# A change to a kernel

A Trainium2 kernel in raw Bass. Each change is traced through the code before it is run; then its result is given, and at the end why.

## The kernel

This version passes the check below. Parts that the changes do not touch are left out, as marked.

~~~python
import concourse.bass as bass
from concourse import mybir
from contextlib import ExitStack
F32 = mybir.dt.float32
F32R = mybir.dt.float32r
BF16 = mybir.dt.bfloat16
I32 = mybir.dt.int32
U32 = mybir.dt.uint32
ALU = mybir.AluOpType
ACT = mybir.ActivationFunctionType
AX = mybir.AxisListType
P = 128
# ... lines 13 to 56 left out
def hold(eng, sem, value):
    eng.wait_ge(sem, value)
    eng.sem_inc(hold.counts[eng.engine], 1)
def run_batches(loop, half, turns):
    half(0, Turn(1), None, None)
    half(1, Turn(1), Turn(1), None)
    with loop(2, turns + 1) as reg:
        half(0, Turn(reg), Turn(reg, -1), Turn(reg, -1))
        half(1, Turn(reg), Turn(reg), Turn(reg, -1))
    half(0, None, Turn(turns), Turn(turns))
    half(1, None, None, Turn(turns))
def lm_block(nc, tokens, emb, w_qT, w_kT, w_v, pos_enc, ln_w, ln_b, in_wT, conv_w, conv_b, dt_bias, A_log,
# ... lines 69 to 85 left out
    FF = w1.shape[1]
    KF = FF // P
    CAP = 2 * T // NE
    NSLOT = NE * CAP
    JS = CAP // P
    GW = 4 * P
    NG = CAP // GW
# ... lines 93 to 96 left out
    with ExitStack() as ctx:
# ... lines 98 to 106 left out
        w_raw = sb("w_raw", [P, 2, KD * FF])
# ... lines 108 to 110 left out
        staged = w_raw[:, :, :].rearrange("p w n -> p (w n)")
# ... lines 112 to 196 left out
        w_hi = [eb(f"w_hi{q}", [P, 2, KD * FF], F32R) for q in range(2)]
        w_lo = [eb(f"w_lo{q}", [P, 2, KD * FF], F32R) for q in range(2)]
        xe = [eb(f"xe{q}", [P, JS, ROW]) for q in range(2)]
# ... lines 200 to 204 left out
        ye = [eb(f"ye{q}", [P, JS, DM]) for q in range(2)]
        e_now = eb("e_now", [P, 1])
        is_first = [eb(f"is_first{q}", [P, JS]) for q in range(2)]
        wd = [eb(f"wd{q}", [P, JS]) for q in range(2)]
        w_slot = [eb(f"w_slot{q}", [P, JS]) for q in range(2)]
        tok_slot = [eb(f"tok_slot{q}", [P, JS], I32) for q in range(2)]
# ... lines 211 to 217 left out
        hold.counts = {nc.vector.engine: sem("dve_held"), nc.gpsimd.engine: sem("pool_held")}
# ... lines 219 to 265 left out
        w_high = sem("w_high")
        w1_split = sem("w1_split")
        w2_split = sem("w2_split")
        xe_loaded = [dma_signal(f"xe{half_}_loaded", 16) for half_ in range(NG)]
# ... lines 270 to 279 left out
        added = sem("added")
        expert_added = sem("expert_added")
        H_BANKS, Y0, CHUNKS = 4, 4 * NG, KF
        CHUNK = 2 * KD * FF // CHUNKS
# ... lines 284 to 292 left out
        PER_TURN = 2 * NG * KF
# ... lines 294 to 298 left out
        def _(sp):
# ... lines 300 to 325 left out
            sp.dma_start(w_raw[:, 0, :].rearrange("p (k f) -> p k f", k=KD),
                         w1[0:DM, :].rearrange("(k p) f -> p k f", p=P)).then_inc(w_loaded, 16)
            sp.dma_start(w_raw[:, 1, :].rearrange("p (k f) -> p k f", k=KF),
# ... lines 329 to 340 left out
            def load_weights(e):
                sp.wait_ge(w1_split, e)
                sp.wait_ge(w2_split, e)
                sp.dma_start(w_raw[:, 0, :].rearrange("p (k f) -> p k f", k=KD),
                             w1[bass.ds(e * DM, DM), :].rearrange("(k p) f -> p k f", p=P)).then_inc(w_loaded, 16)
                sp.dma_start(w_raw[:, 1, :].rearrange("p (k f) -> p k f", k=KF),
                             w2[bass.ds(e * FF, FF), :].rearrange("(k p) f -> p k f", p=P)).then_inc(w_loaded, 16)
            def load_slots(e, q):
                for half_ in range(NG):
                    sp.dma_start(xe[q][:, half_ * 4:half_ * 4 + 4, :],
                                 slots_dram[bass.ds(e * CAP + half_ * GW, GW), :]
                                 .rearrange("(j p) c -> p j c", p=P)).then_inc(xe_loaded[half_][q], 16)
            for q in range(2):
                load_slots(q, q)
            with sp.Fori(1, NE // 2) as r:
                for q in range(2):
                    e = r * 2 + (q - 1)
                    load_weights(e)
                    sp.wait_ge(xeT_psum, e * NG)
# ... lines 360 to 362 left out
            sp.wait_ge(added, 16 * NE * JS)
            sp.wait_ge(expert_added, 2 + NE)
        @block.gpsimd
        def _(pool):
# ... lines 367 to 408 left out
            def gather_next(r, p):
                hold(pool, x_ready[p], x_ready.before(r, p))
                hold(pool, gathered[p], gathered.before(r, p))
                take_tokens(p, r.value(2 * KD, KD * p))
                hold(pool, idx_ready[p], idx_ready.now(r, p))
# ... lines 414 to 420 left out
            def norm_roots(r, p):
                pool.wait_ge(lnv_ready[p], lnv_ready.now(r, p))
                g.tensor_tensor(lnr[p][:, :, :].rearrange("p a c -> p (a c)"),
                                lnv[p][:, :, :].rearrange("p a c -> p (a c)"),
                                neg_half[:, :], ALU.pow).then_inc(lnr_ready[p], 1)
            def segment_inputs(r, p, c):
                pool.wait_ge(a_ready[p], a_ready.now(r, p))
                for part, a_part in ((seg_hi, a_hi), (seg_lo, a_lo)):
                    ins = g.tensor_tensor(part[p][:, c, :, :], bc(tri[:, :].unsqueeze(1), [P, NH, P]),
                                          bc(a_part[p][:, c, :].unsqueeze(2).bitcast(F32), [P, NH, P]), ALU.mult)
                ins.then_inc(seg_in[p], 1)
            def decayed_x(r, p):
                pool.wait_ge(edec_ready[p], edec_ready.now(r, p))
                pool.wait_ge(xdt_ready[p], xdt_ready.now(r, p, 1))
                g.tensor_tensor(xdec[p][:, :].rearrange("p (h d) -> p h d", h=NH),
                                xdt[p][:, 0, :].rearrange("p (h d) -> p h d", h=NH),
                                bc(edec[p][:, :].unsqueeze(2), [P, NH, HD]), ALU.mult).then_inc(xdec_ready[p], 1)
            def skip_x(r, p, c):
                pool.wait_ge(xs_ready[p], xs_ready.now(r, p, c + 1))
                g.tensor_tensor(xs[p][:, c, :].rearrange("p (h d) -> p h d", h=NH),
                                xs[p][:, c, :].rearrange("p (h d) -> p h d", h=NH),
                                bc(dskip[:, :].unsqueeze(2), [P, NH, HD]), ALU.mult).then_inc(skip_ready[p], 1)
            def decay_scores(r, p):
                pool.wait_ge(decay_ready[p], decay_ready.now(r, p))
                pool.wait_ge(gm_ready[p], gm_ready.now(r, p))
                g.tensor_tensor(seg[p][:, 1, :, :], seg[p][:, 1, :, :], bc(gm[p][:, 1, :].unsqueeze(1), [P, NH, P]),
                                ALU.mult).then_inc(m_ready[1][p], 1)
            def gated_root(r, p):
                pool.wait_ge(msq_ready[p], msq_ready.now(r, p))
                g.tensor_tensor(rms[p][:, :], msq[p][:, :], neg_half[:, 0:KD], ALU.pow).then_inc(rms_ready[p], 1)
            def second_root(r, p):
                pool.wait_ge(lv2_ready[p], lv2_ready.now(r, p))
                g.tensor_tensor(lr2[p][:, :], lv2[p][:, :], neg_half[:, 0:KD], ALU.pow).then_inc(lr2_ready[p], 1)
            def with_bias(r, p):
                pool.wait_ge(hb_stored[p], hb_stored.before(r, p))
                pool.wait_ge(h2_ready[p], h2_ready.now(r, p))
                g.tensor_tensor(hb[p][:, :, :], h2[p][:, :, :], bc(bias_b[:, :].unsqueeze(1), [P, KD, DM]),
                                ALU.add).then_inc(hb_ready[p], 1)
            def scatter_rows(t, p):
                pool.wait_ge(s_fill, 16)
                hold(pool, slot_ready[p], slot_ready.now(t, p))
                for c in range(KD):
                    for k in range(2):
                        g.indirect_dma_start(
                            slots_dram, bass.IndirectOffsetOnAxis(ap=slot[p][:, 2 * c + k:2 * c + k + 1], axis=0),
                            rows[p][:, c, :], None, bounds_check=NSLOT - 1, oob_is_err=False)\
                            .then_inc(scattered[p], 16)
            def free_rows(t, p):
                pool.wait_ge(scattered[p], scattered.now(t, p))
                pool.sem_inc(rows_free[p], 1)
            def half(p, f, b, t):
                q = 1 - p
                if f:
                    norm_roots(f, p)
                if b:
                    decayed_x(b, q)
                    decay_scores(b, q)
                    skip_x(b, q, 0)
                    skip_x(b, q, 1)
                if f:
                    gather_next(f, p)
                if t:
                    with_bias(t, p)
                if f:
                    embed_next(f, p)
                if t:
                    scatter_rows(t, p)
                if b:
                    gated_root(b, q)
                if t:
                    free_rows(t, p)
                if f:
                    segment_inputs(f, p, 0)
                if b:
                    second_root(b, q)
                if f:
                    segment_inputs(f, p, 1)
            run_batches(g.Fori, half, PAIRS)
            for p in range(2):
                pool.wait_ge(gathered[p], gathered.credit * (PAIRS + 1))
            pool.drain().then_inc(part_done, 1)
            pool.wait_ge(part_done, 4)
            pool.sem_inc(expert_added, 2)
            def low_weights(n, q, w, done):
# ... lines 505 to 524 stand in the diff
        def _(act):
            sc = nc.scalar
            act.wait_ge(s_wqk, 1)
            sc.activation(wqk[:, :, :].rearrange("p k n -> p (k n)"), bank[0][0][:, :], ACT.Copy,
                          scale=float(DM) ** -0.5).then_inc(s_wqk, 1)
            act.wait_ge(s_consts, 16 * N_LOADS)
            sc.activation(neg_a[:, :], alog[:, :], ACT.Exp).then_inc(s_nega, 1)
            def copy(dst, src, signal_, func=ACT.Copy, **kw):
                sc.activation(dst, src, func, **kw).then_inc(signal_, 1)
            def flat(t):
                return t.rearrange("p a b -> p (a b)")
            act.sem_inc(ss_ready.sem, ss_ready.credit)
            act.wait_ge(gathered[0], gathered.credit)
            copy(flat(xg[0][:, :, :]), flat(xg[0][:, :, :]), rows_scaled[0], scale=float(DM) ** 0.5)
            def transposed_x(r, p):
                act.wait_ge(ss_ready[p], ss_ready.before(r, p))
                act.wait_ge(xT_psum[p], xT_psum.now(r, p))
                copy(flat(xT[p][:, :, :]), bank[p][3][:, :], xT_ready[p])
            def query_side(r, p):
                act.wait_ge(tT_psum[p], tT_psum.now(r, p))
                copy(flat(tT[p][:, :, :]), bank[p][1][:, :], tT_ready[p])
            def score_exps(r, p):
                act.wait_ge(nmax_ready[p], nmax_ready.now(r, p))
                for c in range(KD):
                    ins = sc.activation(probs[p][:, c, :], bank[p][3][:, c * L:(c + 1) * L], ACT.Exp,
                                        bias=nmax[p][:, c:c + 1], accum_out=rsum[p][:, c:c + 1])
                ins.then_inc(probs_ready[p], 1)
            def scale_rows(r, p):
                q = 1 - p
                act.wait_ge(gathered[q], gathered.before(r, q) if q == 1 else gathered.now(r, q))
                copy(flat(xg[q][:, :, :]), flat(xg[q][:, :, :]), rows_scaled[q], scale=float(DM) ** 0.5)
            def norm_2(t, p):
                act.wait_ge(nm2_ready[p], nm2_ready.now(t, p))
                act.wait_ge(rows_free[p], rows_free.before(t, p))
                for c in range(KD):
                    ins = sc.activation(rows[p][:, c, 0:DM], h2[p][:, c, :], ACT.Identity,
                                        scale=lr2[p][:, c:c + 1], bias=nm2[p][:, c:c + 1])
                ins.then_inc(v2_ready[p], 1)
            def residuals(r, p):
                act.wait_ge(hu_coef[p], hu_coef.now(r, p))
                act.wait_ge(hn_ready[p], hn_ready.now(r, p))
                for c in range(KD):
                    ins = sc.activation(hu[p][:, c, :], bank[p][0][:, c * DM:(c + 1) * DM], ACT.Identity,
                                        scale=hu_s[p][:, c:c + 1], bias=hu_b[p][:, c:c + 1])
                ins.then_inc(hu_ready[p], 1)
            def mixer_input(r, p):
                act.wait_ge(hnT_psum[p], hnT_psum.now(r, p))
                for dst in (hT_hi, hT):
                    for k in range(KD):
                        ins = sc.activation(dst[p][:, k, :], bank[p][1][:, k * L:(k + 1) * L], ACT.Identity,
                                            scale=lnw[:, k:k + 1], bias=lnb[:, k:k + 1])
                ins.then_inc(hT_ready[p], 1)
            def dt_exp(r, p):
                act.wait_ge(dtn_ready[p], dtn_ready.now(r, p))
                copy(flat(dtw[p][:, :, :]), flat(dtn[p][:, :, :]), dtw_ready[p], ACT.Exp)
            def last_tap(r, p, i):
                j = GROUPS[i]
                act.wait_ge(xbc_psum[p], xbc_psum.now(r, p, i + 1))
                for h in range(2):
                    m = 2 * j + h
                    ins = sc.activation(xc[p][:, m, :], bank[p][XBC_BANK[i]][:, h * L:(h + 1) * L], ACT.Identity,
                                        scale=cw[:, m, TAPS - 1:TAPS], bias=cb[:, m:m + 1])
                ins.then_inc(tap_ready[p], 1)
            def tanh_conv(r, p, i):
                j = GROUPS[i]
                act.wait_ge(conv_done[p], conv_done.now(r, p, i + 1))
                copy(th[p][:, j, :], flat(xc[p][:, 2 * j:2 * j + 2, :]), th_ready[p], ACT.Tanh)
            def tanh_z(r, p, c):
                act.wait_ge(z_psum[p], z_psum.now(r, p, c + 1))
                copy(sz[p][:, c, :], bank[p][Z_BANK[c]][:, :], tz_ready[p], ACT.Tanh)
            def state_inputs(r, p):
                act.wait_ge(btg_psum[p], btg_psum.now(r, p))
                sc.activation(bs[p][:, :], bank[p][3][:, 0:NS], ACT.Copy)
                copy(ea[p][:, :], bank[p][3][:, 3 * P:3 * P + NH], bs_ready[p], ACT.Exp)
            def decay(r, p, i):
                act.wait_ge(seg_psum[p], seg_psum.now(r, p, i + 1))
                c, half_ = i // 2, i % 2
                copy(seg[p][:, c, 4 * half_:4 * half_ + 4, :].rearrange("p h l -> p (h l)"),
                     bank[p][SEG_BANK[i]][:, :], decay_ready[p], ACT.Exp)
            def end_decay(r, p):
                act.wait_ge(decay_ready[p], decay_ready.now(r, p, 2))
# ... lines 606 to 626 left out
            def half(p, f, b, t):
# ... lines 628 to 675 left out
            run_batches(sc.Fori, half, PAIRS)
# ... lines 677 to 679 left out
            def high_weights(n, q, m):
                if m == 0:
                    act.wait_ge(w_loaded, n * 32)
                    act.wait_ge(y_psum, n * (2 * NG))
                sc.activation(w_hi[q].rearrange("p w n -> p (w n)")[:, m * CHUNK:(m + 1) * CHUNK],
                              w_raw.rearrange("p w n -> p (w n)")[:, m * CHUNK:(m + 1) * CHUNK], ACT.Copy)\
                    .then_inc(w_high, 1)
            def experts(r, last):
                for g in range(2 * NG):
                    for m in range(KF):
# ... lines 690 to 696 left out
                        if g % NG == NG - 1 and not (last and g // NG):
                            high_weights(r * 2 + g // NG, 1 - g // NG, m)
            for m in range(CHUNKS):
# ... lines 700 to 702 left out
        def _(dve):
# ... lines 704 to 730 left out
            vc.tensor_tensor(w_in_lo[:, :, :], w_in, w_in_hi[:, :, :].bitcast(F32), ALU.subtract)\
# ... lines 732 to 735 left out
            def half(p, f, b, t):
# ... lines 737 to 739 left out
                def norm_stats(ch, p, src, st6, mean_var):
                    for c in range(KD):
                        last = ch.mark(vc.bn_stats(st6[:, c, :], src[:, c, :]))
                    hold(dve, ch.sem, ch.value(last))
                    for c in range(KD):
                        last = ch.mark(vc.bn_aggr(mean_var[:, c, :], st6[:, c, :]))
# ... lines 746 to 763 left out
                def apply_norm_1(r, p):
                    dve.wait_ge(lnr_ready[p], lnr_ready.now(r, p))
                    for c in range(KD):
                        ins = vc.tensor_scalar(hn[p][:, c, :], bank[p][0][:, c * DM:(c + 1) * DM],
                                               mv[p][:, c, 0:1], lnr[p][:, 1, c:c + 1], ALU.subtract, ALU.mult)
# ... lines 769 to 772 left out
                def split_hT(r, p):
                    dve.wait_ge(hT_ready[p], hT_ready.now(r, p))
                    vc.tensor_tensor(hT_lo[p][:, :, :], hT[p][:, :, :], hT_hi[p][:, :, :].bitcast(F32), ALU.subtract)\
# ... lines 776 to 783 left out
                def softplus(r, p, n):
# ... lines 785 to 789 left out
                    elif n <= terms + 9:
                        front.wait(softplus.last)
# ... lines 792 to 815 left out
                    elif n == terms + 9:
                        vc.tensor_tensor(a_lo[p][:, :, :], a_[p][:, :, :], a_hi[p][:, :, :].bitcast(F32), ALU.subtract)\
                            .then_inc(a_ready[p], 1)
                    if n < terms + 9:
                        softplus.last = front.mark(ins)
                def conv(r, p, i):
                    j = GROUPS[i]
                    dve.wait_ge(tap_ready[p], tap_ready.now(r, p, i + 1))
                    done = [None, None]
                    for back in range(1, TAPS):
                        for h in range(2):
                            m = 2 * j + h
                            if done[h]:
                                front.wait(done[h])
# ... lines 830 to 833 left out
                            if back < TAPS - 1:
                                done[h] = front.mark(ins)
# ... lines 836 to 885 left out
                def residual(r, p):
# ... lines 887 to 895 left out
                    hold(dve, h2_ready[p], h2_ready.now(r, p))
# ... lines 897 to 910 left out
                def router_top(t, p):
# ... lines 912 to 916 left out
                    last = routing.mark(vc.tensor_tensor(pr[p][:, :, :], le[p][:, :, :],
                                                    bc(linv[p][:, :].unsqueeze(2), [P, KD, NE]), ALU.mult))
                    hold(dve, routing.sem, routing.value(last))
                    for c in range(KD):
                        last = routing.mark(vc.max(top[p][:, c, :], pr[p][:, c, :]))
                    hold(dve, routing.sem, routing.value(last))
# ... lines 923 to 946 left out
                    vc.scalar_tensor_tensor(out=sl[p][:, :], in0=flat(topf[p][:, :, :]), scalar=float(CAP),
                                            in1=offs[p][:, :], op0=ALU.mult, op1=ALU.add)
                    routing.mark(vc.tensor_scalar(valid[p][:, :], offs[p][:, :], float(CAP), None, ALU.is_lt))
                    routing.wait()
                    routing.mark(vc.scalar_tensor_tensor(out=sl[p][:, :], in0=sl[p][:, :], scalar=-float(NSLOT),
                                                    in1=valid[p][:, :], op0=ALU.add, op1=ALU.mult))
                    routing.wait()
                    vc.tensor_scalar(slot[p][:, :], sl[p][:, :], float(NSLOT), None, ALU.add).then_inc(slot_ready[p], 1)
                def count_choices(p):
                    for c in range(KD):
                        routing.mark(vc.tensor_tensor(oh_sum[:, :], oh_sum[:, :], ohs[p][:, c, :], ALU.add))
                        routing.wait()
                    routing.mark(vc.tensor_scalar(tok_iota[:, :], tok_iota[:, :], float(L), None, ALU.add))
                    routing.wait()
                q = 1 - p
                if f:
                    query_max(f, p)
                if b:
                    gate_conv(b, q, 0)
                if t:
                    norm_2_bias(t, p)
                if b:
                    gate_conv(b, q, 1)
                if f:
                    scale_v(f, p)
                if b:
                    gate_conv(b, q, 2)
                    gate_z(b, q, 0)
                    mask_scores(b, q)
                    gate_z(b, q, 1)
                if f:
                    norm_1(f, p)
                if b:
                    times_dt(b, q, 0)
                    decay_scores(b, q, 0)
                if f:
                    apply_norm_1(f, p)
                if t:
                    router_in(t, p)
                if b:
                    times_dt(b, q, 1)
                if t:
                    router_top(t, p)
                if b:
                    gated_y(b, q, 0)
                if f:
                    dt_in(f, p)
                    split_hT(f, p)
                    for n in range(5):
                        softplus(f, p, n)
                if b:
                    gated_y(b, q, 1)
                if t:
                    slots_of(t, p)
                    count_choices(p)
                if f:
                    conv(f, p, 0)
                if b:
                    mean_square(b, q)
                if f:
                    conv(f, p, 1)
                    conv(f, p, 2)
                if b:
                    residual(b, q)
                if f:
                    front.close()
                if b:
                    back.close()
                if t:
                    routing.close()
            run_batches(vc.Fori, half, PAIRS)
            dve.drain().then_inc(part_done, 1)
            dve.wait_ge(part_done, 4)
            dve.sem_inc(xe_split, 1)
            dve.sem_inc(hlo_ready, 2)
            dve.sem_inc(ye_ready, 2)
            prep.mark(vc.memset(e_now[:, :], 0.0))
            prep.wait()
            for m in range(CHUNKS // 2):
                dve.wait_ge(w_high, m + 1)
                at = slice(m * CHUNK, (m + 1) * CHUNK)
                ins = vc.tensor_tensor(w_lo[0][:, 0, at], w_raw[:, 0, at], w_hi[0][:, 0, at].bitcast(F32), ALU.subtract)
            ins.then_inc(w1_split, 1)
            def experts(r, last):
                def slot_infos(e, q):
                    ch = Chain(dve, moe_chain_sem, MOE_LINKS, e, q)
                    for loaded in xe_loaded:
                        dve.wait_ge(loaded[q], loaded.now(e, q))
                    dve.wait_ge(expert_added, e.value(2, q - 1))
                    vc.tensor_tensor(wd[q][:, :], xe[q][:, :, C_W0], xe[q][:, :, C_W0 + 1], ALU.subtract)
                    ch.mark(vc.tensor_scalar(is_first[q][:, :], xe[q][:, :, C_E0], e_now[:, :], None, ALU.is_equal))
                    ch.wait()
                    ch.mark(vc.tensor_tensor(wd[q][:, :], wd[q][:, :], is_first[q][:, :], ALU.mult))
                    ch.wait()
                    vc.tensor_tensor(w_slot[q][:, :], wd[q][:, :], xe[q][:, :, C_W0 + 1], ALU.add)
                    vc.tensor_scalar(e_now[:, :], e_now[:, :], 1.0, None, ALU.add)
                    ch.mark(vc.tensor_copy(tok_slot[q][:, :], xe[q][:, :, C_TOK].bitcast(I32)))
                    hold(dve, ch.sem, ch.value(ch.count))
                    dve.sem_inc(slot_info, 1)
                    ch.close()
                def split_x(g):
                    dve.wait_ge(xeT_psum, r * (2 * NG) + (g + 1 - 2 * NG))
                    for k in range(KD):
                        vc.tensor_copy(xe_hi[g % 2][:, k, :], x_bank[k][:, :]).then_inc(x_half, 1)
                    for k in range(KD):
                        dve.wait_ge(x_half, r * (2 * NG * KD) + (g * KD + k + 1 - 2 * NG * KD))
                        ins = vc.tensor_tensor(xe_lo[g % 2][:, k, :], x_bank[k][:, :], xe_hi[g % 2][:, k, :].bitcast(F32),
                                               ALU.subtract)
                    ins.then_inc(xe_split, 1)
                def split_h(g):
                    for m in range(KF):
                        i = KF * g + m
                        dve.wait_ge(hhi_ready, r * PER_TURN + (H_BANKS + i + 1 - PER_TURN))
                        vc.tensor_tensor(h_lo[:, m, :], hf[m % 2][:, :], h_hi[:, m, :].bitcast(F32), ALU.subtract)\
                            .then_inc(hlo_ready, 1)
                def weigh(g):
                    q, half = g // NG, g % NG
                    for b in range(2):
                        j = 4 * half + 2 * b
                        dve.wait_ge(y_psum, r * (4 * NG) + (Y0 + 2 * g + b + 1 - 4 * NG))
                        vc.tensor_tensor(ye[q][:, j:j + 2, :], y_bank[b][:, :].rearrange("p (j d) -> p j d", j=2),
                                         bc(w_slot[q][:, j:j + 2].unsqueeze(2), [P, 2, DM]), ALU.mult)\
                            .then_inc(ye_ready, 1)
                if last is None:
                    split_x(0)
                    slot_infos(Turn(1), 0)
                    return
                for g in range(2 * NG):
                    split_h(g)
                    if not (last and g + 1 == 2 * NG):
                        split_x(g + 1)
                    weigh(g)
                    if g + 1 == NG:
                        slot_infos(Turn(r), 1)
                    if g + 1 == 2 * NG and not last:
                        slot_infos(Turn(r, 1), 0)
            experts(1, None)
            run_experts(vc.Fori, experts)
        @block.tensor
        def _(pe):
            te = nc.tensor
            pe.wait_ge(s_early, 16 * N_EARLY)
            pe.wait_ge(s_masks, 1)
            for m in range(KD):
                for k in range(KD):
                    ins = te.matmul(bank[0][0][:, m * DM:(m + 1) * DM], wqk_in[:, 0, k, m * P:(m + 1) * P],
                                    wqk_in[:, 1, k, :], start=(k == 0), stop=(k == KD - 1))
            ins.then_inc(s_wqk, 1)
            pe.wait_ge(s_wqk, 2)
            def transposes(p, b, srcs):
                for n, src in enumerate(srcs):
                    ins = te.transpose(bank[p][b][:, n * P:(n + 1) * P], src, ident[:, :])
                return ins
            def half(p, f, b, t):
                def to_xT(r, p):
                    pe.wait_ge(x_ready[p], x_ready.before(r, p))
                    transposes(p, 3, [x[p][:, c, k * P:(k + 1) * P] for k in range(KD) for c in range(KD)])\
                        .then_inc(xT_psum[p], 1)
                def query_side(r, p):
                    pe.wait_ge(xT_ready[p], xT_ready.now(r, p))
                    for m in range(KD):
                        for k in range(KD):
                            ins = te.matmul(bank[p][1][:, m * L:(m + 1) * L], wqk[:, k, m * P:(m + 1) * P],
                                            xT[p][:, k, :], start=(k == 0), stop=(k == KD - 1))
                    ins.then_inc(tT_psum[p], 1)
                def values(r, p):
                    for c in range(KD):
                        for k in range(KD):
                            ins = te.matmul(bank[p][2][:, c * DM:(c + 1) * DM], xT[p][:, k, c * P:(c + 1) * P],
                                            wv[:, k, :], start=(k == 0), stop=(k == KD - 1))
                    ins.then_inc(v_psum[p], 1)
                def scores(r, p):
                    pe.wait_ge(tT_ready[p], tT_ready.now(r, p))
                    for c in range(KD):
                        for k in range(KD):
                            ins = te.matmul(bank[p][3][:, c * L:(c + 1) * L], xT[p][:, k, c * P:(c + 1) * P],
                                            tT[p][:, k, :], start=(k == 0), stop=(k == KD - 1))
                    ins.then_inc(st_psum[p], 1)
                def attend(r, p):
                    pe.wait_ge(v_ready[p], v_ready.now(r, p))
                    pe.wait_ge(h2_ready[p], h2_ready.before(r, p))
                    for c in range(KD):
                        for k in range(KD):
                            ins = te.matmul(bank[p][0][:, c * DM:(c + 1) * DM], probs[p][:, k, c * P:(c + 1) * P],
                                            v[p][:, k, :], start=(k == 0), stop=(k == KD - 1))
                    ins.then_inc(o_psum[p], 1)
                def to_hT(r, p):
                    pe.wait_ge(hn_ready[p], hn_ready.now(r, p))
                    transposes(p, 1, [hn[p][:, c, k * P:(k + 1) * P] for k in range(KD) for c in range(KD)])\
                        .then_inc(hnT_psum[p], 1)
                def project(p, dst, transposed, k, tokens_, columns, first_, last_):
                    h_hi_, h_lo_ = (t[:, k, tokens_] for t in (hT_hi[p], hT_lo[p]))
                    w_hi_, w_lo_ = (t[:, k, columns] for t in (w_in_hi, w_in_lo))
                    pairs_ = ((h_hi_, w_hi_), (h_hi_, w_lo_), (h_lo_, w_hi_))
                    for n, (h_, w_) in enumerate(pairs_):
                        ins = te.matmul(dst, *((w_, h_) if transposed else (h_, w_)), start=first_ and n == 0,
                                        stop=last_ and n == 2)
                    return ins
                def project_dt(r, p):
                    pe.wait_ge(w_in_split, 2)
                    pe.wait_ge(hT_ready[p], hT_ready.now(r, p))
                    for c in range(KD):
                        for k in range(KD):
                            ins = te.matmul(bank[p][1][:, c * NH:(c + 1) * NH], hT[p][:, k, c * P:(c + 1) * P],
                                            w_dt[:, k, :], start=(k == 0), stop=(k == KD - 1))
                    ins.then_inc(dt_psum[p], 1)
                def project_channels(r, p, i):
                    if i == 0:
                        pe.wait_ge(hT_split[p], hT_split.now(r, p))
# ... lines 1156 to 1183 left out
                def segment_sums(r, p, i):
                    c, half = i // 2, i % 2
# ... lines 1186 to 1196 left out
                    for part in (seg_hi, seg_lo):
                        ins = te.matmul(bank[p][SEG_BANK[i]][:, :], below_r[:, :],
                                        part[p][:, c, 4 * half:4 * half + 4, :].rearrange("p h l -> p (h l)"),
# ... lines 1200 to 1315 left out
            run_batches(te.Fori, half, PAIRS)
# ... lines 1317 to 1323 left out
            def experts(r, last):
                def turn_x(g):
                    q, half_ = g // NG % 2, g % NG
                    loaded = xe_loaded[half_]
                    pe.wait_ge(loaded[q], loaded.now(Turn(r, g // (2 * NG)), q))
                    pe.wait_ge(xe_split, r * (2 * NG) + (1 + g - 2 * NG))
                    for k in range(KD):
                        for j in range(4):
                            ins = te.transpose(x_bank[k][:, j * P:(j + 1) * P],
                                               xe[q][:, 4 * half_ + j, k * P:(k + 1) * P], ident[:, :])
                    ins.then_inc(xeT_psum, 1)
                def first_product(g):
                    q = g // NG
                    pe.wait_ge(w1_split, r * 2 + (q - 1))
                    pe.wait_ge(xe_split, r * (2 * NG) + (2 + g - 2 * NG))
                    for m in range(KF):
                        i = KF * g + m
                        pe.wait_ge(hhi_ready, r * PER_TURN + (i + 1 - PER_TURN))
                        for k in range(KD):
                            at = slice(k * FF + m * P, k * FF + (m + 1) * P)
                            ins = three(h_bank[i % H_BANKS][:, :], w_hi[q][:, 0, at], w_lo[q][:, 0, at],
                                        xe_hi[g % 2][:, k, :], xe_lo[g % 2][:, k, :], k == 0, k == KD - 1)
                        ins.then_inc(h_psum, 1)
                def second_product(g):
                    q = g // NG
                    pe.wait_ge(w2_split, r * 2 + (q - 1))
                    for b in range(2):
                        pe.wait_ge(ye_ready, r * (4 * NG) + (2 * g + b + 1 - 4 * NG))
                        for j in (2 * b, 2 * b + 1):
                            dst = y_bank[b][:, (j % 2) * DM:(j % 2 + 1) * DM]
                            for m in range(KF):
# ... lines 1355 to 1357 left out
                                ins = three(dst, h_hi[:, m, j * P:(j + 1) * P], h_lo[:, m, j * P:(j + 1) * P],
                                            w_hi[q][:, 1, at], w_lo[q][:, 1, at], m == 0, m == KF - 1)
                        ins.then_inc(y_psum, 1)
                if last is None:
                    turn_x(0)
                    return
                for g in range(2 * NG):
                    first_product(g)
                    if not (last and g + 1 == 2 * NG):
# ... lines 1367 to 1410 left out
~~~

## The check

Each version is built for the chip and then run in the instruction-level simulator with its race detector on. The run must end, and the outputs must be finite and agree with the reference within bounds. A version can fail by a data race, a semaphore race, a deadlock, NaN or inf, wrong values, a read of memory that it has not written, or a refusal by the build. The simulator fills memory that was never written with NaN and refuses most reads of bytes that still belong to an earlier tile. The race detector takes semaphore waits and drains, with what follows from them, as order. Queue order serves between TensorE's matmuls and transposes, except in the row-tile case below; on another engine it does not order a compute instruction's write after an earlier compute instruction's read, whatever the distance. It also counts as data races, when nothing orders them, two engines on one PSUM bank and 32-partition quadrant, reads included; two matmuls from different row tiles of one tiling mode into one bank and quadrant; and two Pool instructions in which different Q7 cores both read or both write the same 16 partitions, the cores being counted from each operand's start partition. A wait on an engine's compute instruction covers its earlier compute instructions. Most reads of SBUF or PSUM bytes last written under another tensor's name are refused, padding included.

## Change 1, to the kernel above

~~~diff
--- before.py
+++ after.py
@@ -505,20 +505,24 @@
                 pool.wait_ge(w_high, n * CHUNKS + (w - 1) * (CHUNKS // 2))
                 g.tensor_tensor(w_lo[q][:, w, :], w_raw[:, w, :], w_hi[q][:, w, :].bitcast(F32), ALU.subtract)\
                     .then_inc(done, 1)
-            def add_results(n, q):
-                for j in range(JS):
+            def add_results(n, q, half_):
+                for j in range(4 * half_, 4 * half_ + 4):
                     if j % 2 == 0:
                         hold(pool, ye_ready, n * (JS // 2) + (2 + j // 2 + 1 - JS // 2))
                     g.indirect_dma_start(out, bass.IndirectOffsetOnAxis(ap=tok_slot[q][:, j:j + 1], axis=0),
                                          ye[q][:, j, :], None, compute_op=ALU.add).then_inc(added, 16)
-                    hold(pool, added, n * (16 * JS) + (16 * j + 16 - 16 * JS))
+            def all_added(n):
+                pool.wait_ge(added, n * (16 * JS))
                 pool.sem_inc(expert_added, 1)
             def experts(r, last):
                 for q in range(2):
+                    n = r * 2 + (q - 1)
+                    add_results(n, q, 0)
                     if not (last and q):
                         low_weights(r * 2 + q, 1 - q, 0, w1_split)
                         low_weights(r * 2 + q, 1 - q, 1, w2_split)
-                    add_results(r * 2 + (q - 1), q)
+                    add_results(n, q, 1)
+                    all_added(n)
             low_weights(1, 0, 1, w2_split)
             run_experts(g.Fori, experts)
         @block.scalar
~~~

### Trace

1. The diff in order.
 - `add_results(n, q, half_)`: the loop becomes `range(4 * half_, 4 * half_ + 4)`. It touches `tok_slot[q]`, `ye[q]`, `out`, `ye_ready`, `added`.
 - The per-DMA `hold(pool, added, ...)` goes. `all_added(n)` waits once on `added` at `n * (16 * JS)`, then increments `expert_added`.
 - `experts`: half 0 of the adds now precedes both `low_weights` calls; half 1 and `all_added` follow them.

2. Coverage. Two halves give j = 0..3 and 4..7, which is complete only if JS = 8, so NG = 2. T and NE are not printed. The "half" naming in `xe{half_}_loaded` and the 4-column step in `load_slots` fit NG = 2, and `weigh` fills `j = 4 * half + 2 * b`. JS = 8 is taken, with CAP = 1024.

3. Values of `ye_ready`. It starts at 2. For n = 1 the waits are 4n-1 = 3, then 4, 5, 6 for j = 0, 2, 4, 6. `weigh(0)` yields 3 and 4, and `weigh(1)` yields 5 and 6. For n = 2 they are 7..10, from g = 2, 3. At n = NE the last is 4·NE+2, the final count. Each even-j hold also covers j+1, because one `weigh` writes both columns.

4. Does Pool block PE by computing low weights late? For n = 1, half 0 needs `weigh(0)`. DVE reaches it after `split_h(0)` and `split_x(1)`; these need `first_product(0)` and `turn_x(1)`, which rest on expert 1's weights. Then `low_weights(2, 1, 0, ...)` waits `w_high` = 2·CHUNKS - CHUNKS/2. ACT raises that during g = 1, needing `w_loaded` 64 and `y_psum` 8. SP's `load_weights(1)` needs only `w1_split` and `w2_split` at 1, from the prologue. None of this waits for half 1. PE's `first_product(2)` wants `w1_split` 2, issued before half 1. At the last trip `last and q` skips the split and leaves only adds. No cycle shows among the printed waits; SP lines 360-362 are left out.

5. Value of `added`. The old last wait at j = 7 was n·128 + 128 - 128 = 128n, identical to `all_added`. Eight DMAs of 16 make 128, and no DMA of expert n+1 is issued before this wait, so only the full set meets it. One semaphore shared by DMAs in flight is harmful for intermediate values, and none is used now. SP's final `16 * NE * JS` agrees.

6. Reuse of `ye[q]` and `tok_slot[q]`. `slot_infos` waits `expert_added` at 2e + q - 1, meaning expert n-2 is added. The increment follows the full `added` wait, so the DMA reads are over before the rewrite. The same DVE queue runs `weigh` after it. This closes.

7. What now orders two accumulates into `out`? Before, DMA j+1 was issued only after `added` counted DMA j. Now j = 0..3 go out with only `ye_ready` between them. On j = 4..7 the `w_high` and `ye_ready` waits say nothing about `added` either. The Trainium skill's DMA page states that two DMAs through the same queue are not ordered, and that an accumulate reads its destination and writes it later, losing whatever lands between. So disjoint rows are the only protection.

8. Are the rows disjoint? Real entries are: a token picks an expert at most once. Empty slots are the question. CAP = 2·T/NE is the exact mean load, and overflow is sent to NSLOT and dropped by `bounds_check` in `scatter_rows`. Any expert below the mean therefore keeps filled-in rows (the `s_fill` data), and `add_results` still sends all 1024 slots, without the `bounds_check` argument that drops rows in `scatter_rows`. Each `C_TOK` must then name a legal row of `out`. The fill lines are left out; a constant such as 0 would be the simple choice, with zero weight.

9. Following a constant pad row 0: empties sit at the tail of the expert. Token 0 sits early, in j = 0 of its experts, so a tail DMA j = 7 touches row 0 alongside j = 0. Also, an expert short by more than 128 has padding in both j = 6 and j = 7. Both pairs read and write the same DRAM row with no wait between them. By contrast, `scatter_rows` leaves four DMAs unordered safely, since its slots are distinct.

10. Weighing. Order on semaphores and liveness hold. The weak place is the removed hold, which alone ordered overlapping accumulates in `out`. Padded rows must land somewhere legal, and imbalance makes overlap likely. An unordered DRAM access is the expected first report. The remaining doubt is the unseen fill and how rows of an indirect DMA are compared.

Verdict before the run: it fails with a data race (chance of passing: 36 in 100).

### Result

The version failed with a data race.

~~~text
RaceCondition: Single-core race (core 0)
READ(out) without proper synchronization with prior op WRITE(out) that updates added to 16, but this READ only waited on added >= 0. Both are SDMA packets (numbered per (queue, engine) ring, over the whole run, in the order their producers registered them): prior is packet #100 on SWDGE queue 0 (qPoolDynamic) engine 0; current is packet #101 on SWDGE queue 0 (qPoolDynamic) engine 0: same ring (engine 0), but no packet from #100 up to (not including) #101 carries DMB, and a bit on the later packet itself orders nothing before it. Remedy: DMB on the earlier packet (or one between them) if the pr [cut]
Prior Instruction I-551 :  PL DMACopy out=[dt.float32@out_set:[[256, 4224], [1, 256]]] in=[dt.float32@ye0_set:[[2048, 128], [1, 256]], dt.int32@tok_slot0_set:[[8, 128], [1, 1]], R[Pool_last_index_549]] queue=qPoolDynamic mode=Copy oob_is_err=True cce_op=AluOpType.add single_packet=False ant_dge_precooked=False  update:S[added]+=16
Current Instruction I-554 :  PL DMACopy out=[dt.float32@out_set:[[256, 4224], [1, 256]]] in=[dt.float32@ye0_set+256:[[2048, 128], [1, 256]], dt.int32@tok_slot0_set+1:[[8, 128], [1, 1]], R[Pool_last_index_552]] queue=qPoolDynamic mode=Copy oob_is_err=True cce_op=AluOpType.add single_packet=False ant_dge_precooked=False  update:S[added]+=16
~~~

## Trying a fix

Steps 7 and 8 found this: I-551 is the j = 0 accumulate from `ye0` and I-554 the j = 1 accumulate at `ye0_set+256`; the READ of `out` by #101 waited only on `added >= 0`, while #100's WRITE raises `added` to 16. The message is cut in its remedy. Each accumulate after the first must wait for the preceding count; placing that hold before the DMA keeps the low-weight work free to run after half 0.

~~~diff
--- before.py
+++ after.py
@@ -510,4 +510,6 @@
                     if j % 2 == 0:
                         hold(pool, ye_ready, n * (JS // 2) + (2 + j // 2 + 1 - JS // 2))
+                    if j:
+                        hold(pool, added, n * (16 * JS) + (16 * j - 16 * JS))
                     g.indirect_dma_start(out, bass.IndirectOffsetOnAxis(ap=tok_slot[q][:, j:j + 1], axis=0),
                                          ye[q][:, j, :], None, compute_op=ALU.add).then_inc(added, 16)
~~~

Before column j, exactly 128(n - 1) + 16j increments have been issued, so the hold sees every earlier accumulate complete. `all_added` orders the next expert's j = 0 after j = 7. Only one accumulate is then in flight, and the waits demand nothing from later Pool work. The remaining risk lies in left-out lines: a new dependency cycle caused by the later low-weight splits, or register use from another computed wait. Both look small. Chance of passing: 88 in 100.

The patched version passed the check.

The pass confirms that a wait on `added` before each accumulate after the first ends the reported race, and that the split order with `low_weights` between the halves ends without deadlock; the patched version was not run on a chip. The patch removes the reported race by putting back the waits between accumulates that the change took out. It gives up overlap among an expert's eight accumulates, but column 3 may still be in flight during `low_weights`. The printed lines show no other place to mend.

## Why change 1 failed

The Trainium skill's DMA page decides it: one queue does not order two DMAs, and an accumulate on bytes that an earlier DMA also touches needs that DMA's completion semaphore. Before the change the `hold` on `added` after every DMA gave that. The detector may compare the declared range, the whole of `out`, but the unordered copies of `scatter_rows` were not reported, so the message alone does not settle how rows are compared. On a chip an addition is lost only if rows repeat, which rests on the left-out slot fill; chip harm is not settled (not run).

The trace in hindsight. Step 7 decided it. Steps 8 and 9 rested on a guess about the left-out fill, "a constant such as 0". Their pairs, j = 0 with 7 and 6 with 7, are not the reported one, which is the adjacent j = 0 and j = 1. The message names no row, so the fill stays open.

The message's stride 2048 = 8·256 settles step 2's assumed JS = 8. The first run stopped too early to test step 4's absence of a cycle; the patched version, which keeps the order of halves and `low_weights`, ran to its end and bears it out for that order. Its pass also bears out the count of step 5, 128n after each expert.

To carry over. When a change batches the completion waits of accumulating indirect DMAs into one DRAM tensor, check that a wait on each DMA's full semaphore count still precedes any later one that may touch the same rows; the shared queue does not give that order. Rows shown to be distinct need no such order on a chip, but indices only expected to be distinct do not show it.
